# A change to a kernel

A Trainium2 kernel in raw Bass. Each change is traced through the code before it is run; then its result is given, and at the end why.

## The inputs

The reference program's inputs, by name, type and shape:

~~~text
x: float32 [8, 64, 192, 192]
L0_conv_gn1_w: float32 [64]
L0_conv_gn1_b: float32 [64]
L0_conv_afno_w1: float32 [2, 4, 16, 16]
L0_conv_afno_b1: float32 [2, 4, 16]
L0_conv_afno_w2: float32 [2, 4, 16, 16]
L0_conv_afno_b2: float32 [2, 4, 16]
L0_conv_gn2_w: float32 [64]
L0_conv_gn2_b: float32 [64]
L0_conv_fe_w: float32 [64, 64]
L0_conv_fe_b: float32 [64]
L0_conv_g1_w: float32 [128, 64]
L0_conv_g1_b: float32 [128]
L0_conv_bn1_g: float32 [128]
L0_conv_bn1_b: float32 [128]
L0_conv_bn1_rm: float32 [128]
L0_conv_bn1_rv: float32 [128]
L0_conv_ca_w1: float32 [8, 128]
L0_conv_ca_b1: float32 [8]
L0_conv_ca_w2: float32 [128, 8]
L0_conv_ca_b2: float32 [128]
L0_conv_g2_w: float32 [64, 128]
L0_conv_g2_b: float32 [64]
L0_conv_bn2_g: float32 [64]
L0_conv_bn2_b: float32 [64]
L0_conv_bn2_rm: float32 [64]
L0_conv_bn2_rv: float32 [64]
L0_conv_g3_w: float32 [16, 64]
L0_conv_g3_b: float32 [16]
L0_conv_shared_w: float32 [2, 64, 64]
L0_conv_shared_b: float32 [2, 64]
L0_conv_expert_w: float32 [16, 64, 64]
L0_conv_expert_b: float32 [16, 64]
~~~

## The kernel

This version passes the check below. Parts that the changes do not touch are left out, as marked.

~~~python
from contextlib import ExitStack
import numpy as np
import concourse.bass as bass
from concourse import mybir
F32 = mybir.dt.float32
F32R = mybir.dt.float32r
I32 = mybir.dt.int32
ALU = mybir.AluOpType
ACT = mybir.ActivationFunctionType
AX = mybir.AxisListType
B, C, H, W = 8, 64, 192, 192
MODES = 32
NB = 4
BS = C // NB
E, TOPK = 16, 4
GROUPS = 8
GC = C // GROUPS
NPIX = H * W
EPS = 1e-5
P = 128
HH = H // 2
HW2 = HH * W
NM = MODES * MODES
KR = 2 * MODES
CG = 8
NG = C // CG
XT = 2 * CG * W
SLOTS = 4
UROW = 4
UPIX = UROW * W
UNITS = HH // UROW
BODY = 4
BODIES = UNITS // BODY
LROW = 2 * UROW
LPIX = LROW * W
BANK = 512
PAIR = 2 * BANK
STEP = 2 * PAIR
STEPS = HW2 // STEP
PAIRS = 2 * STEPS
OPEN = 16
TEMPERATURE = 2.0
LOG2E = float(np.log2(np.e))
CQ = CG // 2
GROUPS3 = PAIRS // 3
PARTS = UNITS + 2 * GROUPS3
LAG = BODY
CHAIN, GATE_CHAIN = 24, 17
def constants():
# ... lines 50 to 59 left out
    iy = np.tile(iy.reshape(KR, 2 * H), (2, 1))
    twice = np.where(k == 0, 1.0, 2.0)[:, None] / H
    ix = np.stack([cos.T * twice, -sin.T * twice], axis=1)
    ix = np.concatenate([ix[0::2], ix[1::2]]).reshape(KR, W)
    ix = np.tile(ix, (2, 1))
# ... lines 65 to 75 left out
    eye = np.eye(P)
    top = (c < C)[:, None]
    e = np.arange(E)
    before = np.tile((e[None, :] < e[:, None]).reshape(1, E * E), (P, 1))
    slot = np.tile(np.repeat(np.arange(TOPK), E)[None, :], (P, 1))
    index = np.tile(e[None, :], (P, 1))
# ... lines 82 to 85 left out
def block_diagonal(a):
    n, m = a.shape
    out = np.zeros((2 * n, 2 * m), a.dtype)
    out[:n, :m] = a
    out[n:, m:] = a
    return out
def laid_out(i):
    g = {k.removeprefix("L0_conv_"): np.asarray(v) for k, v in i.items()}
    def twice(v):
        return np.tile(v.reshape(-1, 1), (2, 1))
    def afno(w):
        full = np.zeros((2, C, 2, C), w.dtype)
        for n in range(NB):
            s = slice(n * BS, (n + 1) * BS)
            full[0, s, 0, s] = w[0, n]
            full[0, s, 1, s] = w[1, n]
            full[1, s, 0, s] = w[1, n]
            full[1, s, 1, s] = w[0, n]
        return full.reshape(P, P)
    experts = np.zeros((E, P, P + 1), g["expert_w"].dtype)
    for e in range(E):
        experts[e, :, :P] = block_diagonal(g["expert_w"][e].T)
        experts[e, :, P] = np.tile(g["expert_b"][e], 2)
# ... lines 109 to 114 left out
    return dict(
# ... lines 116 to 119 left out
        p_g1=np.tile(g["g1_w"].T, (2, 1)), p_ca1=g["ca_w1"].T, p_ca2=g["ca_w2"].T, p_g2=g["g2_w"].T,
        p_g3=g["g3_w"].T, p_g3b=np.tile(g["g3_b"].reshape(1, E), (P, 1)), p_experts=experts,
# ... lines 122 to 124 left out
def build(nc, d, out):
    ctx = ExitStack()
    with ctx:
        def sb(name, shape, dt=F32):
            return ctx.enter_context(nc.sbuf_tensor(name, shape, dt))
        def sem(name):
            return ctx.enter_context(nc.semaphore(name))
        g_dram = nc.dram_tensor("g_scratch", [B, 2, KR, C, HH], F32, kind="Internal").ap()
        big_h = sb("big_h", [P, HW2])
        big_f = sb("big_f", [P, HW2])
        g_all = sb("g_all", [P, C, HH])
        g_row = sb("g_row", [P, 2, UROW, C])
        y_buf = sb("y_buf", [P, 2, PAIR])
        con = {name: sb("c_" + name, [P, width]) for name, width in
               (("ix", W), ("top", 1), ("before", E * E), ("slot", TOPK * E), ("index", E))}
        par = {name: sb("w_" + name, [rows, width]) for name, rows, width in
               (("cols", P, 21), ("fe", P, P), ("g1", P, P), ("ca1", P, E // 2), ("ca2", E // 2, P), ("g2", P, C),
                ("g3", C, E), ("g3b", P, E))}
        scale2 = sb("scale2", [P, B])
        fe_b = sb("fe_b", [P, P])
        febias = sb("febias", [P, B])
        alpha = sb("alpha", [P, B])
        sh_hi, sh_lo = sb("sh_hi", [P, 2, P], F32R), sb("sh_lo", [P, 2, P], F32R)
        sel_hi, sel_lo = sb("sel_hi", [P, TOPK, P], F32R), sb("sel_lo", [P, TOPK, P], F32R)
        ones = sb("ones", [P, 1])
        mhalf = sb("mhalf", [P, 2])
        twos = sb("twos", [P, TOPK])
        bn = sb("bn", [P, 12])
        gf_parts = sb("gf_parts", [P, UNITS])
        gt = sb("gt", [P, 16])
        sc = sb("sc", [P, E])
        rank = sb("rank", [P, E])
        pick = sb("pick", [P, TOPK, E])
        picked = sb("picked", [P, TOPK, E])
        val = sb("val", [P, TOPK])
# ... lines 160 to 162 left out
        idxf = sb("idxf", [P, TOPK])
        idx = sb("idx", [P, TOPK], I32)
        def sharing(shapes):
            with ExitStack() as lent:
                return [lent.enter_context(nc.sbuf_tensor(name, shape, F32)) for name, shape in shapes]
        h2_wide, = sharing([("h2_wide", [C, P])])
        cmp_a, cmp_b = sharing([("cmp_a", [P, E, E]), ("cmp_b", [P, E, E])])
        w_sel = sb("w_sel", [P, TOPK, P + 1])
        first = {"by": (HH, 2 * KR), "bx": (HH, 4 * KR), "iy": (P, 2 * H), "grp_top": (P, P), "grp_all": (P, P),
                 "eye": (P, P)}
        first_par = {"sh0": (P, P), "sh1": (P, P), "w1": (P, P), "w2": (P, P)}
        views = sharing([("c_" + n, list(v)) for n, v in first.items()] + [("w_" + n, list(v)) for n, v in first_par.items()]
                        + [("sq_cg", [HH, 2, C]), ("sq_dup", [HH, 2, C]), ("st", [P, 32])])
        con.update(zip(first, views))
        par.update(zip(first_par, views[len(first):]))
        sq_cg, sq_dup, st = views[-3:]
        f_hi, f_lo = sb("f_hi", [P, 2, PAIR], F32R), sb("f_lo", [P, 2, PAIR], F32R)
        ps = ctx.enter_context(nc.psum_tensor("ps", [P, 8, BANK], F32))
        xt = [big_h[0:HH, s * XT:(s + 1) * XT].rearrange("p (h c x) -> p h c x", h=2, c=CG) for s in range(SLOTS)]
        sq = [big_h[0:HH, (SLOTS + n) * XT:(SLOTS + n + 1) * XT].rearrange("p (h c x) -> p h c x", h=2, c=CG) for n in range(2)]
        g_st = g_all[:, :, :].rearrange("p c y -> p (c y)").rearrange("p (n r y) -> p n r y", r=2, y=H)
        tt = big_f[0:HH, 0:2 * KR * C].rearrange("p (h k c) -> p h k c", h=2, k=KR)
        o = 2 * KR * C
        xk_modes = big_f[:, o:o + NM].rearrange("p (k c) -> p k c", c=C)
        x_modes, h_modes, o1, s_modes, tmp1, st_modes = (big_f[:, o + n * NM:o + (n + 1) * NM] for n in range(2, 8))
        t_sb = [big_f[:, o + (8 + n) * NM:o + (8 + n) * NM + CQ * W].rearrange("p (c x) -> p c x", x=W) for n in range(2)]
        wgt_s, wgt_x = y_buf[:, 0, :], y_buf[:, 1, :]
        st_v = st_modes.rearrange("p (k c) -> p k c", c=C)
        s_first, s_const = sem("first_const_loaded"), sem("const_loaded")
        s_setup, s_bnvar, s_bnrstd = sem("setup_chain"), sem("bn_var_ready"), sem("bn_rstd_ready")
        s_ready, s_half = sem("setup_done"), sem("powers_of_setup_ready")
        s_passed, s_gfree = sem("wait_passed"), sem("g_staging_free")
        s_xt = [sem(f"xt_loaded{s}") for s in range(SLOTS)]
        s_gst = [sem(f"g_stored{half}") for half in range(2)]
        s_f1, s_t, s_tr, s_tt = sem("f1_done"), sem("t_written"), sem("t_turned"), sem("turned_written")
        s_square = sem("squared")
        s_f2, s_xk, s_x = sem("f2_done"), sem("xk_written"), sem("x_done")
        s_stat, s_sums, s_var, s_rstd = sem("stats_ready"), sem("sums_done"), sem("variance_ready"), sem("rstd_ready")
        s_hm, s_w1, s_o1, s_w2, s_s = sem("h_modes_ready"), sem("w1_done"), sem("o1_written"), sem("w2_done"), sem("s_written")
        s_st, s_stw, s_g, s_gw = sem("st_done"), sem("st_written"), sem("g_done"), sem("g_written")
        s_nb2, s_fs, s_spec, s_chain = sem("shift2_ready"), sem("fe_shift_done"), sem("batch_modes_done"), sem("dve_chain")
        s_xl = [sem(f"x_loaded{s}") for s in range(2)]
        s_gall, s_grow, s_par = sem("g_loaded"), sem("g_rows_written"), sem("batch_weights_ready")
        s_srow, s_h, s_fe, s_feat = sem("s_rows_done"), sem("h_written"), sem("fe_done"), sem("feats_written")
        s_sh, s_shy, s_sacc = sem("shared_done"), sem("shared_gelu_done"), sem("shared_added")
        s_mm, s_ga, s_gd = sem("gate_matmul_done"), sem("gate_act_done"), sem("gate_dve_done")
        s_expo, s_pow = sem("exponents_ready"), sem("powers_written")
        s_gchain, s_idx, s_wsel = sem("gate_chain"), sem("indices_ready"), sem("experts_loaded")
        s_hi, s_lo = sem("feats_high_part_written"), sem("feats_low_part_written")
        s_whi, s_wlo = sem("experts_high_part_written"), sem("experts_low_part_written")
        s_ex, s_exy, s_eacc, s_store = sem("expert_done"), sem("expert_gelu_done"), sem("expert_added"), sem("out_stored")
        block = ctx.enter_context(nc.Block())
        x_y = d["x"].rearrange("b (g c) (h y) w -> (b g) h y c w", g=NG, h=2)
        x_c = d["x"].rearrange("b c (h y) w -> b h c (y w)", h=2)
        out_c = out.rearrange("b c (h y) w -> b h c (y w)", h=2)
        FIRST = ("by", "eye")
        CONSTS = (len(con) - len(FIRST) + len(par) + 2) * 16
        col = lambda n: par["cols"][:, n:n + 1]
        def alone(eng):
            eng.sem_inc(s_passed, 1)
        @block.sync
        def _(sp):
# ... lines 225 to 236 left out
            def load_x(b, l, s):
                for h in range(2):
                    sp.dma_start(big_h[h * C:(h + 1) * C, bass.ds(l * LPIX, LPIX)],
                                 x_c[bass.ds(b, 1), h, :, bass.ds(l * LPIX, LPIX)].rearrange("b c n -> (b c) n"))\
                      .then_inc(s_xl[s], 16)
            def load_g(b, part):
                c = slice(part * C // 2, (part + 1) * C // 2)
                for h in range(2):
                    sp.dma_start(g_all[h * KR:(h + 1) * KR, c], g_dram[bass.ds(b, 1), h, :, c].rearrange("b m c y -> (b m) c y"))\
                      .then_inc(s_gall, 16)
            def store(b, n):
                sp.wait_ge(s_eacc, OPEN + (b * PAIRS + (n + 1) * 2) * TOPK)
                alone(sp)
                sp.wait_ge(s_store, 16 * OPEN + (b * STEPS + n) * 32)
                alone(sp)
                for h in range(2):
                    sp.dma_start(out_c[bass.ds(b, 1), h, :, bass.ds(n * STEP, STEP)].rearrange("b c n -> (b c) n"),
                                 big_h[h * C:(h + 1) * C, bass.ds(n * STEP, STEP)]).then_inc(s_store, 16)
            def batch(b, last):
                with sp.Fori(1, BODIES) as r:
                    for l in range(2):
                        sp.wait_ge(s_h, OPEN + b * UNITS + (r - 1) * BODY + 2 * l + 2)
                        alone(sp)
                        load_x(b, r * 2 + l, l)
                sp.wait_ge(s_idx, b + 1)
                alone(sp)
                for k in range(TOPK):
                    e = sp.value_load(idx[0:1, k:k + 1], min_val=0, max_val=E - 1)
                    sp.dma_start(w_sel[:, k], d["p_experts"][bass.ds(e, 1)].rearrange("e p n -> (e p) n")).then_inc(s_wsel, 16)
                for n in range(2):
                    store(b, n)
                if not last:
                    sp.wait_ge(s_grow, (b + 1) * UNITS)
                    alone(sp)
                    for part in range(2):
                        load_g(b + 1, part)
                    sp.wait_ge(s_store, 16 * OPEN + (b * STEPS + 2) * 32)
                    alone(sp)
                    for l in range(2):
                        load_x(b + 1, l, l)
# ... lines 277 to 291 left out
        def _(pe):
# ... lines 293 to 300 left out
            def f1(b, q):
                s = q % SLOTS
                pe.wait_ge(s_xt[s], (b * 2 + q // SLOTS + 1) * 32)
                pe.wait_ge(s_t, OPEN + b * NG + q)
                alone(pe)
                for c2 in range(CQ // 2):
                    for h in range(2):
                        for cq in range(2):
                            c = cq * CQ + 2 * c2
                            i = mm(ps[cq * KR:(cq + 1) * KR, c2, 0:2 * W], con["by"][:, h * KR:(h + 1) * KR],
                                   xt[s][:, h, c:c + 2, :].rearrange("p c x -> p (c x)"), start=(h == 0), stop=(h == 1))
                i.then_inc(s_f1, 1)
            def turn(b, q):
                pe.wait_ge(s_t, OPEN + b * NG + q + 1)
                pe.wait_ge(s_tt, OPEN + b * NG + q)
                for xc in range(2):
                    for c in range(CQ):
                        i = nc.tensor.transpose(ps[0:HH, 2 + xc, c * P:(c + 1) * P], t_sb[q % 2][:, c, xc * HH:(xc + 1) * HH],
                                                con["eye"][:, :])
                i.then_inc(s_tr, 1)
            def modes(b, tiles):
                def tile(q):
                    if tiles and q < NG:
                        f1(b + 1, q)
                    if tiles and q >= 1:
                        turn(b + 1, q - 1)
# ... lines 327 to 351 left out
                pe.wait_ge(s_stat, 3 * b + 2)
                mm(ps[:, 6, 2:4], con["grp_top"][:, :], st[:, 0:2], start=True, stop=True).then_inc(s_sums, 1)
                tile(2)
                pe.wait_ge(s_hm, b + 1)
# ... lines 356 to 378 left out
                for g in range(8):
                    if g == 1:
                        tile(6)
                        pe.wait_ge(s_stat, 3 * b + 3)
                        mm(ps[:, 6, 0:2], con["grp_all"][:, :], st[:, 16:18], start=True, stop=True).then_inc(s_sums, 1)
                        tile(7)
                        pe.wait_ge(s_nb2, b + 1)
                        mm(ps[:, 6, 4:5], par["fe"][:, :], st[:, 20:21], start=True, stop=True).then_inc(s_fs, 1)
                        tile(8)
                        pe.wait_ge(s_spec, OPEN + b + 1)
# ... lines 389 to 408 left out
            def srows(b, u, j):
                pe.wait_ge(s_grow, b * UNITS + u + 1)
                pe.wait_ge(s_h, OPEN + b * UNITS + u)
                alone(pe)
                for r in range(UROW):
                    for h in range(2):
                        k = slice(h * C, (h + 1) * C)
                        i = mm(ps[k, r // 2, (r % 2) * W:(r % 2 + 1) * W], g_row[k, j % 2, r, :], con["ix"][k, :],
                               start=True, stop=True)
                i.then_inc(s_srow, 1)
            def fe(b, u):
                pe.wait_ge(s_h, OPEN + b * UNITS + u + 1)
                pe.wait_ge(s_feat, OPEN + b * UNITS + u)
                for half in range(2):
                    i = mm(ps[:, 2 + half, 0:2 * W], fe_b[:, :], big_h[:, bass.ds(u * UPIX + half * 2 * W, 2 * W)],
                           start=True, stop=True)
                i.then_inc(s_fe, 1)
            def conv(bank, w_hi, w_lo, slot, n):
                for w, f, part in ((w_lo, f_hi, 0), (w_hi, f_lo, 1), (w_hi, f_hi, 2)):
                    for half in range(2):
                        i = mm(ps[:, bank + half, 0:n], w, f[:, slot, half * n:(half + 1) * n], start=(part == 0), stop=(part == 2))
                return i
            def shared(b, u, j, convs=(0, 1)):
                pe.wait_ge(s_lo, b * PARTS + u + 1)
                alone(pe)
                for k in convs:
                    pe.wait_ge(s_shy, OPEN + (b * UNITS + u - 1) * 2 + k + 1)
                    conv(4 + 2 * k, sh_hi[:, k, :], sh_lo[:, k, :], j % 2, 2 * W).then_inc(s_sh, 1)
            def expert(b, g, j):
                if j < 2:
                    pe.wait_ge(s_lo, b * PARTS + UNITS + 2 * g + j + 1)
                    alone(pe)
                for k in range(TOPK):
                    pe.wait_ge(s_exy, OPEN + (b * PAIRS + 3 * g + j - 1) * TOPK + k + 1)
                    if j < 2:
                        i = conv(2 * k, sel_hi[:, k, :], sel_lo[:, k, :], j, BANK)
                    else:
                        for half in range(2):
                            i = mm(ps[:, 2 * k + half, :], w_sel[:, k, 0:P],
                                   big_f[:, bass.ds((3 * g + j) * PAIR + half * BANK, BANK)], start=True, stop=True)
                    i.then_inc(s_ex, 1)
            pe.wait_ge(s_gw, OPEN + B * 8)
            with pe.Fori(0, B) as b:
                pe.wait_ge(s_par, b + 1)
                pe.wait_ge(s_exy, OPEN + b * PAIRS * TOPK)
                for u in range(LAG):
                    srows(b, u, u)
                    if u:
                        fe(b, u - 1)
                with pe.Fori(LAG // BODY, BODIES) as r:
                    for j in range(BODY):
                        srows(b, r * BODY + j, j)
                        fe(b, r * BODY + j - 1)
                        shared(b, r * BODY + j - LAG, j)
                fe(b, UNITS - 1)
                u = UNITS - LAG
                shared(b, u, u, (0,))
                pe.wait_ge(s_gd, 2 * b + 1)
                mm(ps[:, 0, 0:1], par["g1"][:, :], gt[:, 0:1], start=True, stop=True).then_inc(s_mm, 1)
                shared(b, u, u, (1,))
                pe.wait_ge(s_ga, 4 * b + 1)
                mm(ps[0:E // 2, 0, 1:2], par["ca1"][:, :], gt[:, 1:2], start=True, stop=True).then_inc(s_mm, 1)
                shared(b, u + 1, u + 1, (0,))
                pe.wait_ge(s_ga, 4 * b + 2)
                mm(ps[:, 0, 2:3], par["ca2"][:, :], gt[0:E // 2, 2:3], start=True, stop=True).then_inc(s_mm, 1)
                shared(b, u + 1, u + 1, (1,))
                pe.wait_ge(s_gd, 2 * b + 2)
                mm(ps[0:C, 0, 3:4], par["g2"][:, :], gt[:, 4:5], start=True, stop=True).then_inc(s_mm, 1)
                shared(b, u + 2, u + 2, (0,))
                pe.wait_ge(s_ga, 4 * b + 4)
                mm(ps[:, 0, 8:8 + E], h2_wide[:, :], par["g3"][:, :], start=True, stop=True).then_inc(s_mm, 1)
                shared(b, u + 2, u + 2, (1,))
                shared(b, u + 3, u + 3)
                pe.wait_ge(s_wlo, b + 1)
                pe.wait_ge(s_shy, OPEN + (b + 1) * UNITS * 2)
                alone(pe)
                with pe.Fori(0, GROUPS3) as g:
                    for j in range(3):
                        expert(b, g, j)
        @block.scalar
        def _(act):
            a = nc.scalar.activation
            act.sem_inc(s_t, OPEN)
            act.sem_inc(s_tt, OPEN)
            act.sem_inc(s_gw, OPEN)
            act.sem_inc(s_feat, OPEN)
            act.sem_inc(s_shy, OPEN)
            act.sem_inc(s_exy, OPEN)
            def t_out(b, q):
                act.wait_ge(s_f1, OPEN + b * NG + q + 1)
                act.wait_ge(s_tr, OPEN + b * NG + q - 1)
                a(t_sb[q % 2].rearrange("p (a c) x -> p a (c x)", a=2), ps[:, 0:2, 0:2 * W], ACT.Copy).then_inc(s_t, 1)
            def turned_out(b, q):
                act.wait_ge(s_tr, OPEN + b * NG + q + 1)
                act.wait_ge(s_f2, OPEN + b)
                for xc in range(2):
                    src = ps[0:HH, 2 + xc, :].rearrange("p (c u k) -> p k u c", c=CQ, u=2)
                    dst = tt[:, xc, :, q * CG:(q + 1) * CG].rearrange("p k (u c) -> p k u c", u=2)
                    i = a(dst, src, ACT.Copy)
                i.then_inc(s_tt, 1)
            def modes(b, tiles):
                def tile(q):
                    if tiles and q < NG:
                        t_out(b + 1, q)
                    if tiles and q >= 1:
                        turned_out(b + 1, q - 1)
# ... lines 515 to 523 left out
                act.wait_ge(s_st, b + 1)
                a(st_modes.rearrange("p (a n) -> p a n", a=2), ps[:, 4:6, :], ACT.Copy).then_inc(s_stw, 1)
                tile(5)
                act.wait_ge(s_gfree, OPEN + b)
# ... lines 528 to 546 left out
            def feats(b, u):
                act.wait_ge(s_fe, b * UNITS + u + 1)
                a(big_f[:, bass.ds(u * UPIX, UPIX)].rearrange("p (a n) -> p a n", a=2), ps[:, 2:4, 0:2 * W], ACT.Gelu,
                  bias=gt[:, 10:11], accum_out=gf_parts[:, bass.ds(u, 1)]).then_inc(s_feat, 1)
            def unit_high(b, u, j):
                act.wait_ge(s_feat, OPEN + b * UNITS + u + 1)
                act.wait_ge(s_sh, OPEN + (b * UNITS + u - 1) * 2)
                alone(act)
                a(f_hi[:, j % 2, 0:UPIX], big_f[:, bass.ds(u * UPIX, UPIX)], ACT.Copy).then_inc(s_hi, 1)
            def pair_high(b, g, j):
                act.wait_ge(s_ex, OPEN + (b * PAIRS + 3 * g - 2 + j) * TOPK)
                a(f_hi[:, j, :], big_f[:, bass.ds((3 * g + j) * PAIR, PAIR)], ACT.Copy).then_inc(s_hi, 1)
            def shared_gelu(b, u, convs=(0, 1)):
                for k in convs:
                    act.wait_ge(s_sh, OPEN + (b * UNITS + u) * 2 + k + 1)
                    act.wait_ge(s_sacc, OPEN + (b * UNITS + u - 1) * 2 + k + 1)
                    a(y_buf[:, k, 0:UPIX].rearrange("p (a n) -> p a n", a=2), ps[:, 4 + 2 * k:6 + 2 * k, 0:2 * W], ACT.Gelu,
                      bias=col(SB0 + k)).then_inc(s_shy, 1)
            def expert_gelu(b, p):
                for k in range(TOPK):
                    act.wait_ge(s_ex, OPEN + (b * PAIRS + p) * TOPK + k + 1)
                    act.wait_ge(s_eacc, OPEN + (b * PAIRS + p) * TOPK + k - 1)
                    a(y_buf[:, k % 2, :].rearrange("p (a n) -> p a n", a=2), ps[:, 2 * k:2 * k + 2, :], ACT.Gelu,
                      bias=w_sel[:, k, P:P + 1]).then_inc(s_exy, 1)
            act.wait_ge(s_spec, OPEN + B)
            with act.Fori(0, B) as b:
                act.wait_ge(s_par, b + 1)
                act.wait_ge(s_eacc, OPEN + b * PAIRS * TOPK)
                for u in range(LAG - 1):
                    feats(b, u)
                unit_high(b, 0, 0)
                with act.Fori(LAG // BODY, BODIES) as r:
                    for j in range(BODY):
                        feats(b, r * BODY + j - 1)
                        unit_high(b, r * BODY + j - LAG + 1, j + 1)
                        shared_gelu(b, r * BODY + j - LAG)
                feats(b, UNITS - 1)
                u = UNITS - LAG
                unit_high(b, u + 1, u + 1)
                shared_gelu(b, u, (0,))
                act.wait_ge(s_mm, 5 * b + 1)
                a(gt[:, 1:2], ps[:, 0, 0:1], ACT.Gelu, bias=bn[:, 1:2], scale=bn[:, 2:3]).then_inc(s_ga, 1)
                shared_gelu(b, u, (1,))
                act.wait_ge(s_mm, 5 * b + 2)
                a(gt[0:E // 2, 2:3], ps[0:E // 2, 0, 1:2], ACT.Gelu, bias=par["cols"][0:E // 2, CAB1:CAB1 + 1])\
                    .then_inc(s_ga, 1)
                unit_high(b, u + 2, u + 2)
                shared_gelu(b, u + 1)
                act.wait_ge(s_mm, 5 * b + 4)
                a(gt[0:C, 5:6], ps[0:C, 0, 3:4], ACT.Gelu, bias=bn[0:C, 5:6], scale=bn[0:C, 4:5]).then_inc(s_ga, 1)
                act.wait_ge(s_ga, 4 * b + 3)
                a(h2_wide[:, :], con["before"][0:C, 0:P], ACT.Identity, bias=gt[0:C, 5:6], scale=0.0).then_inc(s_ga, 1)
                unit_high(b, u + 3, u + 3)
                shared_gelu(b, u + 2)
                pair_high(b, 0, 0)
                act.wait_ge(s_wsel, (b + 1) * TOPK * 16)
                a(sel_hi[:, :, :], w_sel[:, :, 0:P], ACT.Copy).then_inc(s_whi, 1)
                shared_gelu(b, u + 3)
                pair_high(b, 0, 1)
                act.wait_ge(s_sacc, OPEN + (b + 1) * UNITS * 2)
                alone(act)
                def group(g, last):
                    for j in range(3):
                        expert_gelu(b, 3 * g + j)
                        if j < 2 and not last:
                            pair_high(b, g + 1, j)
                with act.Fori(0, GROUPS3 - 1) as g:
# ... lines 614 to 616 left out
        def _(pool):
# ... lines 618 to 624 left out
            nc.gpsimd.memset(twos[:, :], 2.0)
            nc.gpsimd.memset(mhalf[:, :], -0.5).then_inc(s_half, 1)
            pool.sem_inc(s_gfree, OPEN)
            pool.wait_ge(s_half, 1)
            pool.wait_ge(s_bnvar, 1)
            nc.gpsimd.tensor_tensor(bn[:, 8:10], bn[:, 6:8], mhalf[:, :], ALU.pow).then_inc(s_bnrstd, 1)
            with pool.Fori(0, B) as b:
                pool.wait_ge(s_var, 2 * b + 1)
                nc.gpsimd.tensor_tensor(st[:, 6:7], st[:, 5:6], mhalf[:, 0:1], ALU.pow).then_inc(s_rstd, 1)
                pool.wait_ge(s_var, 2 * b + 2)
                nc.gpsimd.tensor_tensor(st[:, 25:26], st[:, 24:25], mhalf[:, 0:1], ALU.pow).then_inc(s_rstd, 1)
                for half in range(2):
                    n = slice(half * 8, half * 8 + 8)
# ... lines 638 to 647 left out
            def rows(b, u, j):
                pool.wait_ge(s_srow, OPEN + b * UNITS + u - 1)
                nc.gpsimd.tensor_copy(g_row[:, j % 2], g_all[:, :, bass.ds(u * UROW, UROW)].rearrange("p c y -> p y c"))\
                    .then_inc(s_grow, 1)
            with pool.Fori(0, B) as b:
# ... lines 653 to 657 left out
                pool.wait_ge(s_expo, 2 * b + 1)
                nc.gpsimd.tensor_tensor(gt[:, 13:14], twos[:, 0:1], gt[:, 3:4], ALU.pow).then_inc(s_pow, 1)
                pool.wait_ge(s_expo, 2 * b + 2)
                nc.gpsimd.tensor_tensor(ex[:, :], twos[:, :], expo[:, :], ALU.pow).then_inc(s_pow, 1)
        @block.vector
        def _(dve):
            v = nc.vector
            stt, ts, tt_ = v.scalar_tensor_tensor, v.tensor_scalar, v.tensor_tensor
            MUL, ADD, SUB = ALU.mult, ALU.add, ALU.subtract
            def chained(semaphore, base):
                count = [0]
                def link(ins):
                    count[0] += 1
                    ins.then_inc(semaphore, 1)
                    dve.wait_ge(semaphore, base + count[0])
                return link, count
# ... lines 674 to 678 left out
            def s_(n):
                return st[:, n:n + 1]
            MEAN, MEANSQ = float(H) / (GC * NPIX), 1.0 / (GC * NPIX)
            def squares(b, q):
                s = q % SLOTS
                dve.wait_ge(s_xt[s], (b * 2 + q // SLOTS + 1) * 32)
                dve.wait_ge(s_square, OPEN + b * NG + q - 1)
                for h in range(2):
                    for c in range(CG):
                        i = v.tensor_tensor_reduce(out=sq[q % 2][:, h, c, :], in0=xt[s][:, h, c, :], in1=xt[s][:, h, c, :], scale=1.0,
                                                   scalar=0.0, op0=MUL, op1=ADD, accum_out=sq_cg[:, h, q * CG + c:q * CG + c + 1])
                i.then_inc(s_square, 1)
            def modes(b, tiles):
                link, n_chain = chained(s_chain, b * CHAIN)
                def tile(q):
                    if tiles:
                        squares(b + 1, q)
                dve.wait_ge(s_square, OPEN + (b + 1) * NG)
                tt_(sq_dup[:, 0, :], sq_cg[:, 0, :], sq_cg[:, 1, :], ADD)
                tt_(sq_dup[:, 1, :], sq_cg[:, 0, :], sq_cg[:, 1, :], ADD).then_inc(s_stat, 1)
                dve.wait_ge(s_stat, 3 * b + 1)
                tile(0)
# ... lines 701 to 711 left out
                link(stt(s_(4), s_(2), s_(2), s_(3), MUL, SUB))
                ts(s_(5), s_(4), -1.0, EPS, MUL, ADD).then_inc(s_var, 1)
                dve.wait_ge(s_rstd, 2 * b + 1)
                link(tt_(s_(7), s_(6), col(GN1W), MUL))
# ... lines 716 to 718 left out
                link(ts(h_modes, x_modes, s_(7), None, MUL))
                stt(h_modes[0:C, 0:1], st[0:C, 9:10], -float(H), h_modes[0:C, 0:1], MUL, ADD).then_inc(s_hm, 1)
                tile(3)
                dve.wait_ge(s_w2, b + 1)
                link(ts(s_modes.rearrange("p (a n) -> p a n", a=2), ps[:, 6:8, :], col(AB2), None, ADD))
                stt(s_modes[0:C, 0:1], st[0:C, 9:10], -float(H), s_modes[0:C, 0:1], MUL, ADD).then_inc(s_s, 1)
                dve.wait_ge(s_s, b + 1)
                tile(4)
# ... lines 727 to 736 left out
                link(stt(s_(14), x_modes[:, 0:1], s_(8), s_modes[:, 0:1], MUL, ADD))
                tt_(s_(17), s_(14), top, MUL).then_inc(s_stat, 1)
                tile(5)
                dve.wait_ge(s_sums, 3 * b + 3)
                link(ts(s_(21), ps[:, 6, 1:2], MEAN, None, MUL))
                link(ts(s_(22), ps[:, 6, 0:1], MEANSQ, None, MUL))
                link(stt(s_(23), s_(21), s_(21), s_(22), MUL, SUB))
                ts(s_(24), s_(23), -1.0, EPS, MUL, ADD).then_inc(s_var, 1)
                dve.wait_ge(s_rstd, 2 * b + 2)
                link(tt_(s_(26), s_(25), col(GN2W), MUL))
                stt(s_(20), s_(21), s_(26), col(GN2B), MUL, SUB).then_inc(s_nb2, 1)
                link(v.tensor_copy(scale2[:, bass.ds(b, 1)], s_(26)))
                dve.wait_ge(s_fs, b + 1)
                stt(febias[:, bass.ds(b, 1)], ps[:, 6, 4:5], -1.0, col(FEB), MUL, ADD).then_inc(s_spec, 1)
                dve.wait_ge(s_spec, OPEN + b + 1)
                assert n_chain[0] == CHAIN, n_chain
                tile(6)
                tile(7)
            for q in range(NG):
                squares(0, q)
            dve.wait_ge(s_const, CONSTS)
            link, _n = chained(s_setup, 0)
            link(v.memset(ones[:, :], 1.0))
            for k in range(2):
                link(v.tensor_copy(sh_hi[:, k, :], par[f"sh{k}"][:, :]))
                link(tt_(sh_lo[:, k, :], par[f"sh{k}"][:, :], sh_hi[:, k, :], SUB))
            for w in ("w1", "w2"):
                q = par[w][C:P, 0:C]
                link(ts(q, q, -1.0, None, MUL))
            link(ts(bn[:, 6:7], col(BN1RV), EPS, None, ADD))
            link(ts(bn[:, 7:8], col(BN2RV), EPS, None, ADD))
            v.tensor_copy(bn[:, 10:11], bn[:, 6:7]).then_inc(s_bnvar, 1)
            dve.wait_ge(s_bnrstd, 1)
            link(tt_(bn[:, 0:1], bn[:, 8:9], col(BN1G), MUL))
            link(tt_(bn[:, 1:2], col(G1B), col(BN1RM), SUB))
            link(stt(bn[:, 1:2], bn[:, 1:2], bn[:, 0:1], col(BN1B), MUL, ADD))
            link(ts(bn[:, 2:3], bn[:, 0:1], 1.0 / NPIX, None, MUL))
            link(tt_(bn[:, 4:5], bn[:, 9:10], col(BN2G), MUL))
            link(tt_(bn[:, 5:6], col(G2B), col(BN2RM), SUB))
            link(stt(bn[:, 5:6], bn[:, 5:6], bn[:, 4:5], col(BN2B), MUL, ADD))
            ts(bn[:, 3:4], col(CAB2), -2.0 * LOG2E, None, MUL).then_inc(s_ready, 1)
            with dve.Fori(0, B - 1) as b:
                modes(b, True)
            modes(B - 1, False)
            def h_unit(b, u, l, s):
                dve.wait_ge(s_xl[s], (b * BODIES + l + 1) * 32)
                dve.wait_ge(s_srow, OPEN + b * UNITS + u + 1)
                hv = big_h[:, bass.ds(u * UPIX, UPIX)].rearrange("p (a n) -> p a n", a=2)
                stt(hv, hv, gt[:, 11:12], ps[:, 0:2, 0:2 * W], MUL, ADD).then_inc(s_h, 1)
            def unit_low(b, u, j):
                dve.wait_ge(s_hi, b * PARTS + u + 1)
                dve.wait_ge(s_sh, OPEN + (b * UNITS + u - 1) * 2)
                tt_(f_lo[:, j % 2, 0:UPIX], big_f[:, bass.ds(u * UPIX, UPIX)], f_hi[:, j % 2, 0:UPIX], SUB).then_inc(s_lo, 1)
            def pair_low(b, g, j):
                dve.wait_ge(s_hi, b * PARTS + UNITS + 2 * g + j + 1)
                dve.wait_ge(s_ex, OPEN + (b * PAIRS + 3 * g - 2 + j) * TOPK)
                tt_(f_lo[:, j, :], big_f[:, bass.ds((3 * g + j) * PAIR, PAIR)], f_hi[:, j, :], SUB).then_inc(s_lo, 1)
            def shared_add(b, u, convs=(0, 1)):
                hv = big_h[:, bass.ds(u * UPIX, UPIX)]
                for k in convs:
                    dve.wait_ge(s_shy, OPEN + (b * UNITS + u) * 2 + k + 1)
                    dve.wait_ge(s_sacc, OPEN + (b * UNITS + u) * 2 + k)
                    stt(hv, y_buf[:, k, 0:UPIX], 0.5, hv, MUL, ADD).then_inc(s_sacc, 1)
            def expert_add(b, p):
                hv = big_h[:, bass.ds(p * PAIR, PAIR)]
                for k in range(TOPK):
                    dve.wait_ge(s_exy, OPEN + (b * PAIRS + p) * TOPK + k + 1)
                    dve.wait_ge(s_eacc, OPEN + (b * PAIRS + p) * TOPK + k)
                    stt(hv, y_buf[:, k % 2, :], gate[:, k:k + 1], hv, MUL, ADD).then_inc(s_eacc, 1)
            with dve.Fori(0, B) as b:
                link, n_chain = chained(s_gchain, b * GATE_CHAIN)
                v.tensor_copy(gt[:, 10:11], febias[:, bass.ds(b, 1)])
                v.tensor_copy(gt[:, 11:12], alpha[:, bass.ds(b, 1)])
                link(v.tensor_copy(gt[:, 12:13], scale2[:, bass.ds(b, 1)]))
                ts(fe_b[:, :], par["fe"][:, :], gt[:, 12:13], None, MUL).then_inc(s_par, 1)
                for u in range(LAG):
                    h_unit(b, u, u // BODY, u % BODY // 2)
                unit_low(b, 0, 0)
                with dve.Fori(LAG // BODY, BODIES) as r:
                    for j in range(BODY):
                        h_unit(b, r * BODY + j, r, j // 2)
                        unit_low(b, r * BODY + j - LAG + 1, j + 1)
                        shared_add(b, r * BODY + j - LAG)
                u = UNITS - LAG
                dve.wait_ge(s_feat, OPEN + (b + 1) * UNITS)
                v.tensor_reduce(gt[:, 0:1], gf_parts[:, :], AX.X, ADD).then_inc(s_gd, 1)
                unit_low(b, u + 1, u + 1)
                shared_add(b, u, (0,))
                shared_add(b, u, (1,))
                unit_low(b, u + 2, u + 2)
                dve.wait_ge(s_mm, 5 * b + 3)
                ts(gt[:, 3:4], ps[:, 0, 2:3], -2.0 * LOG2E, bn[:, 3:4], MUL, ADD).then_inc(s_expo, 1)
                dve.wait_ge(s_pow, 2 * b + 1)
                link(ts(gt[:, 14:15], gt[:, 13:14], 1.0, None, ADD))
                link(v.reciprocal(gt[:, 15:16], gt[:, 14:15]))
                tt_(gt[:, 4:5], gt[:, 1:2], gt[:, 15:16], MUL).then_inc(s_gd, 1)
                shared_add(b, u + 1)
                dve.wait_ge(s_mm, 5 * b + 5)
                link(tt_(sc[:, :], ps[:, 0, 8:8 + E], par["g3b"][:, :], ADD))
                s_j = sc[:, :].rearrange("p (a j) -> p a j", a=1).to_broadcast([P, E, E])
                s_e = sc[:, :].rearrange("p (e a) -> p e a", a=1).to_broadcast([P, E, E])
                link(tt_(cmp_a[:, :, :], s_j, s_e, ALU.is_gt))
                link(tt_(cmp_b[:, :, :], s_j, s_e, ALU.is_equal))
                link(tt_(cmp_b[:, :, :], cmp_b[:, :, :], con["before"][:, :].rearrange("p (e j) -> p e j", e=E), MUL))
                link(tt_(cmp_a[:, :, :], cmp_a[:, :, :], cmp_b[:, :, :], ADD))
                link(v.tensor_reduce(rank[:, :], cmp_a[:, :, :], AX.X, ADD))
                over_k = lambda t: t.rearrange("p (a e) -> p a e", a=1).to_broadcast([P, TOPK, E])
                link(tt_(pick[:, :, :], con["slot"][:, :].rearrange("p (k e) -> p k e", k=TOPK), over_k(rank[:, :]),
                         ALU.is_equal))
                link(tt_(picked[:, :, :], pick[:, :, :], over_k(con["index"][:, :]), MUL))
                link(v.tensor_reduce(idxf[:, :], picked[:, :, :], AX.X, ADD))
                ts(idx[:, :], idxf[:, :], float(E - 1), None, ALU.min).then_inc(s_idx, 1)
                link(tt_(picked[:, :, :], pick[:, :, :], over_k(sc[:, :]), MUL))
                link(v.tensor_reduce(val[:, :], picked[:, :, :], AX.X, ADD))
                ts(expo[:, :], val[:, :], val[:, 0:1], LOG2E / TEMPERATURE, SUB, MUL).then_inc(s_expo, 1)
                unit_low(b, u + 3, u + 3)
                shared_add(b, u + 2)
                pair_low(b, 0, 0)
                dve.wait_ge(s_whi, b + 1)
                tt_(sel_lo[:, :, :], w_sel[:, :, 0:P], sel_hi[:, :, :], SUB).then_inc(s_wlo, 1)
                shared_add(b, u + 3)
                dve.wait_ge(s_pow, 2 * b + 2)
                link(v.tensor_reduce(gt[:, 7:8], ex[:, :], AX.X, ADD))
                link(v.reciprocal(gt[:, 8:9], gt[:, 7:8]))
                link(ts(gate[:, :], ex[:, :], gt[:, 8:9], None, MUL))
                assert n_chain[0] == GATE_CHAIN, n_chain
                pair_low(b, 0, 1)
                alone(dve)
                def group(g, last):
                    for j in range(3):
                        expert_add(b, 3 * g + j)
                        if j < 2 and not last:
                            pair_low(b, g + 1, j)
                with dve.Fori(0, GROUPS3 - 1) as g:
                    group(g, False)
                group(GROUPS3 - 1, True)
def kernel(**inputs):
    import concourse.bacc as bacc
    from concourse.bass_utils import run_bass_kernel_spmd
    nc = bacc.Bacc("TRN2", target_bir_lowering=False, num_devices=1)
    arrays = {k: np.ascontiguousarray(a) for k, a in {**laid_out(inputs), **constants()}.items()}
    d = {k: nc.dram_tensor(k, a.shape, mybir.dt.from_np(a.dtype), kind="ExternalInput").ap() for k, a in arrays.items()}
    out = nc.dram_tensor("out", (B, C, H, W), F32, kind="ExternalOutput").ap()
    build(nc, d, out)
    r = run_bass_kernel_spmd(nc, [arrays], core_ids=[0])
    return r.results[0]["out"]
~~~

## The check

Each version is built for the chip and then run in the instruction-level simulator with its race detector on. The run must end, and the outputs must be finite and agree with the reference within bounds. A version can fail by a data race, a semaphore race, a deadlock, NaN or inf, wrong values, a read of memory that it has not written, or a refusal by the build. The simulator fills memory that was never written with NaN and refuses most reads of bytes that still belong to an earlier tile.

## Change 1, to the kernel above

~~~diff
--- before.py
+++ after.py
@@ -136,18 +136,16 @@
         g_row = sb("g_row", [P, 2, UROW, C])
         y_buf = sb("y_buf", [P, 2, PAIR])
         con = {name: sb("c_" + name, [P, width]) for name, width in
-               (("ix", W), ("top", 1), ("before", E * E), ("slot", TOPK * E), ("index", E))}
+               (("ix", W), ("before", E * E), ("slot", TOPK * E), ("index", E))}
         par = {name: sb("w_" + name, [rows, width]) for name, rows, width in
                (("cols", P, 21), ("fe", P, P), ("g1", P, P), ("ca1", P, E // 2), ("ca2", E // 2, P), ("g2", P, C),
                 ("g3", C, E), ("g3b", P, E))}
-        scale2 = sb("scale2", [P, B])
+        scale2 = sb("scale2", [P, B + 1])
         fe_b = sb("fe_b", [P, P])
-        febias = sb("febias", [P, B])
-        alpha = sb("alpha", [P, B])
+        febias = sb("febias", [P, B + 1])
+        alpha = sb("alpha", [P, B + 1])
         sh_hi, sh_lo = sb("sh_hi", [P, 2, P], F32R), sb("sh_lo", [P, 2, P], F32R)
         sel_hi, sel_lo = sb("sel_hi", [P, TOPK, P], F32R), sb("sel_lo", [P, TOPK, P], F32R)
-        ones = sb("ones", [P, 1])
-        mhalf = sb("mhalf", [P, 2])
         twos = sb("twos", [P, TOPK])
         bn = sb("bn", [P, 12])
         gf_parts = sb("gf_parts", [P, UNITS])
@@ -169,13 +167,13 @@
         cmp_a, cmp_b = sharing([("cmp_a", [P, E, E]), ("cmp_b", [P, E, E])])
         w_sel = sb("w_sel", [P, TOPK, P + 1])
         first = {"by": (HH, 2 * KR), "bx": (HH, 4 * KR), "iy": (P, 2 * H), "grp_top": (P, P), "grp_all": (P, P),
-                 "eye": (P, P)}
+                 "eye": (P, P), "top": (P, 1)}
         first_par = {"sh0": (P, P), "sh1": (P, P), "w1": (P, P), "w2": (P, P)}
         views = sharing([("c_" + n, list(v)) for n, v in first.items()] + [("w_" + n, list(v)) for n, v in first_par.items()]
-                        + [("sq_cg", [HH, 2, C]), ("sq_dup", [HH, 2, C]), ("st", [P, 32])])
+                        + [("sq_cg", [HH, 2, C]), ("sq_dup", [HH, 2, C]), ("st", [P, 32]), ("ones", [P, 1]), ("mhalf", [P, 2])])
         con.update(zip(first, views))
         par.update(zip(first_par, views[len(first):]))
-        sq_cg, sq_dup, st = views[-3:]
+        sq_cg, sq_dup, st, ones, mhalf = views[-5:]
         f_hi, f_lo = sb("f_hi", [P, 2, PAIR], F32R), sb("f_lo", [P, 2, PAIR], F32R)
         ps = ctx.enter_context(nc.psum_tensor("ps", [P, 8, BANK], F32))
         xt = [big_h[0:HH, s * XT:(s + 1) * XT].rearrange("p (h c x) -> p h c x", h=2, c=CG) for s in range(SLOTS)]
@@ -207,7 +205,7 @@
         s_sh, s_shy, s_sacc = sem("shared_done"), sem("shared_gelu_done"), sem("shared_added")
         s_mm, s_ga, s_gd = sem("gate_matmul_done"), sem("gate_act_done"), sem("gate_dve_done")
         s_expo, s_pow = sem("exponents_ready"), sem("powers_written")
-        s_gchain, s_idx, s_wsel = sem("gate_chain"), sem("indices_ready"), sem("experts_loaded")
+        s_gchain, s_idx, s_wsel = sem("gate_chain"), sem("indices_ready"), [sem(f"expert{k}_loaded") for k in range(TOPK)]
         s_hi, s_lo = sem("feats_high_part_written"), sem("feats_low_part_written")
         s_whi, s_wlo = sem("experts_high_part_written"), sem("experts_low_part_written")
         s_ex, s_exy, s_eacc, s_store = sem("expert_done"), sem("expert_gelu_done"), sem("expert_added"), sem("out_stored")
@@ -262,7 +260,7 @@
                 alone(sp)
                 for k in range(TOPK):
                     e = sp.value_load(idx[0:1, k:k + 1], min_val=0, max_val=E - 1)
-                    sp.dma_start(w_sel[:, k], d["p_experts"][bass.ds(e, 1)].rearrange("e p n -> (e p) n")).then_inc(s_wsel, 16)
+                    sp.dma_start(w_sel[:, k], d["p_experts"][bass.ds(e, 1)].rearrange("e p n -> (e p) n")).then_inc(s_wsel[k], 16)
                 for n in range(2):
                     store(b, n)
                 if not last:
@@ -439,6 +437,12 @@
                     pe.wait_ge(s_lo, b * PARTS + UNITS + 2 * g + j + 1)
                     alone(pe)
                 for k in range(TOPK):
+                    if j == 0:
+                        pe.wait_ge(s_wlo, b * TOPK + k + 1)
+                        alone(pe)
+                    if j == 0 and k == 2:
+                        pe.wait_ge(s_shy, OPEN + (b + 1) * UNITS * 2)
+                        alone(pe)
                     pe.wait_ge(s_exy, OPEN + (b * PAIRS + 3 * g + j - 1) * TOPK + k + 1)
                     if j < 2:
                         i = conv(2 * k, sel_hi[:, k, :], sel_lo[:, k, :], j, BANK)
@@ -449,10 +453,12 @@
                     i.then_inc(s_ex, 1)
             pe.wait_ge(s_gw, OPEN + B * 8)
             with pe.Fori(0, B) as b:
-                pe.wait_ge(s_par, b + 1)
-                pe.wait_ge(s_exy, OPEN + b * PAIRS * TOPK)
+                pe.wait_ge(s_exy, OPEN + b * PAIRS * TOPK - 3)
                 for u in range(LAG):
                     srows(b, u, u)
+                    if u == 0:
+                        pe.wait_ge(s_par, b + 1)
+                        pe.wait_ge(s_exy, OPEN + b * PAIRS * TOPK)
                     if u:
                         fe(b, u - 1)
                 with pe.Fori(LAG // BODY, BODIES) as r:
@@ -479,9 +485,6 @@
                 mm(ps[:, 0, 8:8 + E], h2_wide[:, :], par["g3"][:, :], start=True, stop=True).then_inc(s_mm, 1)
                 shared(b, u + 2, u + 2, (1,))
                 shared(b, u + 3, u + 3)
-                pe.wait_ge(s_wlo, b + 1)
-                pe.wait_ge(s_shy, OPEN + (b + 1) * UNITS * 2)
-                alone(pe)
                 with pe.Fori(0, GROUPS3) as g:
                     for j in range(3):
                         expert(b, g, j)
@@ -571,9 +574,9 @@
             act.wait_ge(s_spec, OPEN + B)
             with act.Fori(0, B) as b:
                 act.wait_ge(s_par, b + 1)
-                act.wait_ge(s_eacc, OPEN + b * PAIRS * TOPK)
                 for u in range(LAG - 1):
                     feats(b, u)
+                act.wait_ge(s_eacc, OPEN + b * PAIRS * TOPK)
                 unit_high(b, 0, 0)
                 with act.Fori(LAG // BODY, BODIES) as r:
                     for j in range(BODY):
@@ -592,15 +595,16 @@
                     .then_inc(s_ga, 1)
                 unit_high(b, u + 2, u + 2)
                 shared_gelu(b, u + 1)
+                unit_high(b, u + 3, u + 3)
                 act.wait_ge(s_mm, 5 * b + 4)
                 a(gt[0:C, 5:6], ps[0:C, 0, 3:4], ACT.Gelu, bias=bn[0:C, 5:6], scale=bn[0:C, 4:5]).then_inc(s_ga, 1)
                 act.wait_ge(s_ga, 4 * b + 3)
                 a(h2_wide[:, :], con["before"][0:C, 0:P], ACT.Identity, bias=gt[0:C, 5:6], scale=0.0).then_inc(s_ga, 1)
-                unit_high(b, u + 3, u + 3)
-                shared_gelu(b, u + 2)
+                shared_gelu(b, u + 2, (0,))
+                act.wait_ge(s_sh, OPEN + (b * UNITS + u + 3) * 2)
+                alone(act)
                 pair_high(b, 0, 0)
-                act.wait_ge(s_wsel, (b + 1) * TOPK * 16)
-                a(sel_hi[:, :, :], w_sel[:, :, 0:P], ACT.Copy).then_inc(s_whi, 1)
+                shared_gelu(b, u + 2, (1,))
                 shared_gelu(b, u + 3)
                 pair_high(b, 0, 1)
                 act.wait_ge(s_sacc, OPEN + (b + 1) * UNITS * 2)
@@ -757,6 +761,8 @@
             dve.wait_ge(s_const, CONSTS)
             link, _n = chained(s_setup, 0)
             link(v.memset(ones[:, :], 1.0))
+            for t in (alpha, febias, scale2):
+                v.memset(t[:, B:B + 1], 0.0)
             for k in range(2):
                 link(v.tensor_copy(sh_hi[:, k, :], par[f"sh{k}"][:, :]))
                 link(tt_(sh_lo[:, k, :], par[f"sh{k}"][:, :], sh_hi[:, k, :], SUB))
@@ -791,6 +797,17 @@
                 dve.wait_ge(s_hi, b * PARTS + UNITS + 2 * g + j + 1)
                 dve.wait_ge(s_ex, OPEN + (b * PAIRS + 3 * g - 2 + j) * TOPK)
                 tt_(f_lo[:, j, :], big_f[:, bass.ds((3 * g + j) * PAIR, PAIR)], f_hi[:, j, :], SUB).then_inc(s_lo, 1)
+            def sel_parts(b, k):
+                dve.wait_ge(s_wsel[k], (b + 1) * 16)
+                v.tensor_copy(sel_hi[:, k, :], w_sel[:, k, 0:P]).then_inc(s_whi, 1)
+                dve.wait_ge(s_whi, b * TOPK + k + 1)
+                tt_(sel_lo[:, k, :], w_sel[:, k, 0:P], sel_hi[:, k, :], SUB).then_inc(s_wlo, 1)
+            def batch_parameters(b):
+                v.tensor_copy(gt[:, 10:11], febias[:, bass.ds(b, 1)])
+                v.tensor_copy(gt[:, 11:12], alpha[:, bass.ds(b, 1)])
+                return v.tensor_copy(gt[:, 12:13], scale2[:, bass.ds(b, 1)])
+            def fe_weights():
+                ts(fe_b[:, :], par["fe"][:, :], gt[:, 12:13], None, MUL).then_inc(s_par, 1)
             def shared_add(b, u, convs=(0, 1)):
                 hv = big_h[:, bass.ds(u * UPIX, UPIX)]
                 for k in convs:
@@ -803,12 +820,11 @@
                     dve.wait_ge(s_exy, OPEN + (b * PAIRS + p) * TOPK + k + 1)
                     dve.wait_ge(s_eacc, OPEN + (b * PAIRS + p) * TOPK + k)
                     stt(hv, y_buf[:, k % 2, :], gate[:, k:k + 1], hv, MUL, ADD).then_inc(s_eacc, 1)
+            batch_parameters(0).then_inc(s_gchain, 1)
+            dve.wait_ge(s_gchain, 1)
+            fe_weights()
             with dve.Fori(0, B) as b:
-                link, n_chain = chained(s_gchain, b * GATE_CHAIN)
-                v.tensor_copy(gt[:, 10:11], febias[:, bass.ds(b, 1)])
-                v.tensor_copy(gt[:, 11:12], alpha[:, bass.ds(b, 1)])
-                link(v.tensor_copy(gt[:, 12:13], scale2[:, bass.ds(b, 1)]))
-                ts(fe_b[:, :], par["fe"][:, :], gt[:, 12:13], None, MUL).then_inc(s_par, 1)
+                link, n_chain = chained(s_gchain, 1 + b * GATE_CHAIN)
                 for u in range(LAG):
                     h_unit(b, u, u // BODY, u % BODY // 2)
                 unit_low(b, 0, 0)
@@ -830,7 +846,8 @@
                 link(ts(gt[:, 14:15], gt[:, 13:14], 1.0, None, ADD))
                 link(v.reciprocal(gt[:, 15:16], gt[:, 14:15]))
                 tt_(gt[:, 4:5], gt[:, 1:2], gt[:, 15:16], MUL).then_inc(s_gd, 1)
-                shared_add(b, u + 1)
+                unit_low(b, u + 3, u + 3)
+                shared_add(b, u + 1, (0,))
                 dve.wait_ge(s_mm, 5 * b + 5)
                 link(tt_(sc[:, :], ps[:, 0, 8:8 + E], par["g3b"][:, :], ADD))
                 s_j = sc[:, :].rearrange("p (a j) -> p a j", a=1).to_broadcast([P, E, E])
@@ -849,17 +866,22 @@
                 link(tt_(picked[:, :, :], pick[:, :, :], over_k(sc[:, :]), MUL))
                 link(v.tensor_reduce(val[:, :], picked[:, :, :], AX.X, ADD))
                 ts(expo[:, :], val[:, :], val[:, 0:1], LOG2E / TEMPERATURE, SUB, MUL).then_inc(s_expo, 1)
-                unit_low(b, u + 3, u + 3)
+                shared_add(b, u + 1, (1,))
                 shared_add(b, u + 2)
+                sel_parts(b, 0)
                 pair_low(b, 0, 0)
-                dve.wait_ge(s_whi, b + 1)
-                tt_(sel_lo[:, :, :], w_sel[:, :, 0:P], sel_hi[:, :, :], SUB).then_inc(s_wlo, 1)
-                shared_add(b, u + 3)
+                sel_parts(b, 1)
+                shared_add(b, u + 3, (0,))
+                sel_parts(b, 2)
+                shared_add(b, u + 3, (1,))
+                sel_parts(b, 3)
                 dve.wait_ge(s_pow, 2 * b + 2)
                 link(v.tensor_reduce(gt[:, 7:8], ex[:, :], AX.X, ADD))
                 link(v.reciprocal(gt[:, 8:9], gt[:, 7:8]))
                 link(ts(gate[:, :], ex[:, :], gt[:, 8:9], None, MUL))
+                link(batch_parameters(b + 1))
                 assert n_chain[0] == GATE_CHAIN, n_chain
+                fe_weights()
                 pair_low(b, 0, 1)
                 alone(dve)
                 def group(g, last):
~~~

### Trace

1. Hunks in order.
- Allocation: `top`, `ones`, `mhalf` move into the `sharing` views under `f_hi`/`f_lo`; `scale2`, `febias`, `alpha` gain column B.
- `s_wsel` becomes four semaphores, and the SP loads increment `s_wsel[k]`.
- PE `expert`: waits on `s_wlo` per k, and on `s_shy` at j=0, k=2; the old waits before the expert loop go.
- PE batch start: `s_exy` minus 3 before the first `srows`; `s_par` and full `s_exy` after it.
- ACT: the `s_eacc` wait moves behind three `feats`; `unit_high(u+3)` and `pair_high(0,0)` move up with an `s_sh` wait; the `sel_hi` copy goes.
- DVE: memsets of column B, `sel_parts`, `batch_parameters`, `fe_weights`, chain base 1, reordered tail.

2. Space. Large buffers in bytes per partition: 73728 × 2 + 24576 + 2048 + 8192 = 182272. Printed `con` 2112 and `par` 2036 give 186420; `fe_b` 512, sh 2048, sel 4096, `w_sel` 2064 and f 16384 give 211524. Small tensors add roughly 1 KiB, against about 208 KiB, so this is tight. The net change is −16 + 12 bytes unpadded. If each tensor is padded to 32 bytes, three 32-byte slots go and three are added. The total does not grow. The views hold about 7.8 KiB, under the 16 KiB of `f_hi` and `f_lo` that take the place.

3. Do the moved views survive until their last read? `mhalf` is read by Pool before `s_rstd` 2b+2; DVE waits for that before `s_spec`. `top` is read by DVE in `tt_(s_(17), s_(14), top, MUL)`, before the same increment. ACT's first `f_hi` write follows `act.wait_ge(s_spec, OPEN + B)`, and `f_lo` follows `f_hi`. The Pool batch code printed uses `twos`, which stays. Uses of `ones` lie in modes lines that are left out. `con` keeps its length, so `CONSTS` is unchanged. Closed as far as printed.

4. Column B. At b=7 `batch_parameters(8)` reads column 8. `v.memset(t[:, B:B + 1], 0.0)` writes all three, and many linked DVE waits follow before the read. Bounds hold at width 9.

5. Chain count. Per batch: 2 for the sigmoid, 6 through `rank`, 3 through `idxf`, 2 through `val`, 3 for the gate, 1 for the parameters = 17 = `GATE_CHAIN`. The prologue adds one, and the base is `1 + b * GATE_CHAIN`. Batch 0 waits 2..18, batch 1 starts at 19. Exact.

6. Is `fe_b` or `gt` column 10 overwritten while batch b still uses it? The rewrite comes after `dve.wait_ge(s_feat, OPEN + (b + 1) * UNITS)`, so every `feats` of b is done, hence every `fe`. Column 11 is read only by DVE `h_unit`. Column 12 is linked before `fe_weights`. `s_par` is b+2 after batch b, and PE and ACT of batch b+1 wait for exactly b+2. The reduce of `gf_parts` also precedes that increment, and the Trainium skill's warning that a Vector drain does not protect a same-engine read is met by the link on column 12.

7. PE batch start. `srows(b,0)` writes banks 0 and 1. Their last reader is `expert_gelu` of pair 17, k=0, which brings `s_exy` to OPEN + b·72 − 3. The wait names that value. The fe banks 2 and 3 are written only after the full `s_exy`, placed at u=0 before `fe(b,0)`. At b=0 the visible DVE read late in modes is bank 6, and `s_gw` covers the ACT tail; other modes reads are left out.

8. ACT `feats` before `s_eacc`: they write `big_f` pixels 0 to 2303, which belong to pairs 0 to 2. `feats(b+1,0)` waits for `s_fe`, which PE issues after its experts; DVE `pair_low` reads of those pairs preceded `s_lo`, which PE waited for. No `y_buf` write occurs before the moved wait. Closed.

9. Expert weights. `sel_parts(b,k)` waits `s_wsel[k]` at (b+1)·16, copies, waits `s_whi` b·4+k+1, subtracts into `sel_lo`. Only one DMA per batch feeds each semaphore, and the next is issued after `s_idx`, which DVE raises after consuming this one; no mixed counts. PE waits `s_wlo` b·4+k+1 before conv k. ACT's bias `w_sel[:, k, P:P + 1]` has lost its direct wait, but `s_ex` for k follows `s_wlo`, which follows the load. At j=2 PE reads `w_sel` after all four waits. Rewrites in batch b+1: DVE has passed every `s_exy` of b, so the matmuls and biases are complete. `cmp_a` and `h2_wide` alias `w_sel`; both come after the same completion.
The copy from F32 to F32R on DVE is a form already used for `sh_hi`.

10. Early PSUM use by experts. k=0 writes banks 0 and 1; the gate's last read there is `sc`, before `s_idx` and thus before `s_wlo`. ACT's bank-0 reads precede `s_ga` 4b+4, which PE awaited. k=1 writes banks 2 and 3, free since `s_feat`. k=2 and k=3 share banks with shared convs; `s_shy` at (b+1)·48 stands before k=2 and precedes k=3 in program order. The PSUM rule of the Trainium skill, guard by bank, is kept.

11. `f_hi` slot 0. UNITS=24, u=20. `pair_high(0,0)` overwrites what shared unit 22 reads. Its own `s_ex` wait does not cover that. `act.wait_ge(s_sh, OPEN + (b * UNITS + u + 3) * 2)` is 46 for b=0, meaning units 0..22 with both convs. Slot 1: `shared_gelu(b, u + 3)` waits 48 before `pair_high(0,1)`. `unit_high(23)` waits 44, covering unit 21. `f_lo` slot 0 is rewritten after `s_hi`, behind the same waits. The order of `s_hi` and `s_lo` remains units 0..23, then pairs.

12. Deadlock by hand, b=0 tail. ACT gelu 21 needs adds of 20, done. ACT `unit_high(23)` needs `s_sh` 44; PE gives it before g2. DVE supplies `s_gd` 2, then `unit_low(23)`, then add(21,0). PE shared(22,0) needs gelu(21,0), done. ACT writes `h2_wide`, PE runs g3. ACT gelu(22,0) needs `s_sacc` 43, which is add(21,0), placed before DVE's `s_mm` 5 wait. PE shared(22,1) needs gelu(21,1), done. ACT then passes 46. gelu(22,1) needs add(21,1), after the DVE gate chain, which depends only on `s_mm` 5. Adds of 22 follow, then gelu 23, then adds of 23. `sel_parts` depends only on SP after `s_idx`. `pair_low(0,1)` needs `pair_high(0,1)`, after gelu 23, whose k=1 needs add(22,1). No cycle. Early expert convs wait for nothing that DVE or ACT withholds: `s_shy` 48 comes from gelu 23.

13. `y_buf`. gelu(22,0) overwrites slot 0 after add(21,0); the split order keeps each k matched. Experts start on ACT after all `s_sacc`. Closed.

14. Weighing. No fault was met. The riskiest access is the early `pair_high(0,0)` write into slot 0, closed by the `s_sh` wait at u+3. What remains is unseen uses of `ones` and `alpha`. The forecast is a pass.

Verdict before the run: it passes the check (chance of passing: 86 in 100).

### Result

The version passed the check.

## Why change 1 passed

A near version failed with a data race:

~~~text
RaceCondition: Single-core race (core 0)
WRITE(f_hi) without proper synchronization with prior op READ(f_hi) which is PE instruction #2761, but this WRITE is only synchronized with PE instructions through #2754.
Prior Instruction I-1908 :  PE Matmult out=[dt.float32@ps_set+3584:[[4096, 128], [1, 384]]] in=[dt.float32r@f_hi_set+384:[[2048, 128], [1, 384]], dt.float32r@sh_hi_set+128:[[256, 128], [1, 128]]] start_tensor_calc=False stop_tensor_calc=True tile_size=(128, 128) tile_position=(0, 0)  update:S[shared_done]++1
[cut]
~~~

From that version to this one:

~~~diff
--- before.py
+++ after.py
@@ -602,4 +602,6 @@
                 a(h2_wide[:, :], con["before"][0:C, 0:P], ACT.Identity, bias=gt[0:C, 5:6], scale=0.0).then_inc(s_ga, 1)
                 shared_gelu(b, u + 2, (0,))
+                act.wait_ge(s_sh, OPEN + (b * UNITS + u + 3) * 2)
+                alone(act)
                 pair_high(b, 0, 0)
                 shared_gelu(b, u + 2, (1,))
~~~

The change moves `pair_high(b, 0, 0)` ahead of `shared_gelu(b, u + 2, (1,))`. It overwrites `f_hi` slot 0, which `shared(b, u + 2, u + 2, (1,))` on PE still reads, since unit 22 also uses slot 0. The helper's own wait on `s_ex` concerns expert convs and does not cover that read. `act.wait_ge(s_sh, OPEN + (b * UNITS + u + 3) * 2)` keeps it right: for b=0 it asks for 46 above OPEN, that is both convs of units 0 to 22.

The near version lacks this wait. Its last wait on `s_sh` before the write is inside `shared_gelu(b, u + 2, (0,))`, which asks for 45, only the first conv of unit 22. The message fits: the read is at `f_hi_set+384` (slot 0, second half) with `sh_hi_set+128` (conv 1), into `ps_set+3584` (bank 7), and it updates `shared_done`. The gap from #2754 to #2761 equals the g3 matmul plus six matmuls of conv 1, if only matmuls are counted. The diff confirms that the pair is unit 22's second conv: the added wait raises the count from 45 to 46, and only that conv lies between.

The rule, from the message and the code: a write needs a wait that covers every earlier reader on another engine. The Trainium skill likewise says engines synchronise only through semaphores.

On a chip. No chip run of this version is shown, and a pass in the simulator leaves that open.

The trace in hindsight. The forecast was right. Step 11 decided it: it asked who still reads slot 0, saw that the `s_ex` wait misses it, and closed it with 46, exactly the line the near version lacks. Step 2 is slightly off in "The views hold about 7.8 KiB": the printed views take 7808 + 16 = 7824 bytes unpadded, about 7.6 KiB; the conclusion that they fit under 16 KiB stands. The other recounted numbers agree: 211524, 17 links, 72, 48, 46. Steps 3, 7 and 14 rested partly on left-out lines (`ones`, other modes reads, `alpha`); the pass shows no fault there in the simulator. It also settles the tight space total of step 2.

To carry over. When a write to a shared double buffer is moved earlier in an engine's stream, recount which conv of which unit the last remaining semaphore wait covers, since a wait for the first of two convs does not protect the second conv's read.
